# Attention pipeline regrouped into two-pair trips, with PSUM banks reassigned and the slot-clearing DMAs moved

A Trainium2 kernel in raw Bass, reviewed for correctness before it was run.

## The reference

~~~python
import numpy as np
import jax
import jax.numpy as jnp
def _softmax(x, axis=-1):
    return jax.nn.softmax(x, axis=axis)
def _gelu(x):
    return jax.nn.gelu(x, approximate=True)
def _silu(x):
    return jax.nn.silu(x)
def _sigmoid(x):
    return jax.nn.sigmoid(x)
def _layernorm(x, axis=-1, eps=1e-05):
    m = jnp.mean(x, axis=axis, keepdims=True)
    v = jnp.var(x, axis=axis, keepdims=True)
    return (x - m) / jnp.sqrt(v + eps)
def _scatter_add(tgt, idx, src, axis=0):
    return tgt.at[idx].add(src)
def _segment_sum(src, seg, n):
    return jax.ops.segment_sum(src, seg, n)
kernel_name = 'mk_early_fusion_d1_tok_img1024_r4_a6e3a4'
def setup_inputs(seed: int=0):
    np.random.seed(seed)
    _w = jnp.asarray
    def _rec_inputs():
        import jax
        import jax.numpy as jnp
        _rk = jax.random.key(seed)
        x = -0.00016672 + 0.999947 * jax.random.normal(jax.random.fold_in(_rk, 1), (32, 3, 96, 96), jnp.float32)
        txt = 0.00180885 + 1.15405 * jax.random.normal(jax.random.fold_in(_rk, 2), (32, 77, 256), jnp.float32)
        return (x, txt)
    x, txt = _rec_inputs()
    def _L0_tok_setup():
        import jax, jax.numpy as jnp
        import numpy as np
        PATCH = 16
        def _patchify(x, p):
            B, C, H, W = x.shape
            nh, nw = (H // p, W // p)
            x = x.reshape(B, C, nh, p, nw, p)
            x = x.transpose(0, 2, 4, 1, 3, 5)
            return x.reshape(B, nh * nw, C * p * p)
        key = jax.random.key(seed)
        k1, k2, k3, k4, k5 = jax.random.split(key, 5)
        B, C, H = (64, 3, 96)
        d_model = 256
        p = PATCH
        num_patches = (H // p) ** 2
        in_dim = p * p * C
        x = jax.random.normal(k1, (B, C, H, H), dtype=jnp.float32)
        bound = 1.0 / np.sqrt(in_dim)
        W = jax.random.uniform(k2, (d_model, in_dim), dtype=jnp.float32, minval=-bound, maxval=bound)
        b = jax.random.uniform(k3, (d_model,), dtype=jnp.float32, minval=-bound, maxval=bound)
        cls_token = jax.random.normal(k4, (1, 1, d_model), dtype=jnp.float32)
        pos_enc = jax.random.normal(k5, (1, num_patches + 1, d_model), dtype=jnp.float32)
        return {'x': x, 'W': W, 'b': b, 'cls_token': cls_token, 'pos_enc': pos_enc}
    _L0_tok_all = _L0_tok_setup()
    _L0_tok_in = {k: v for k, v in _L0_tok_all.items() if k in ('W', 'b', 'cls_token', 'pos_enc')}
    del _L0_tok_all
    def _L0_attn_setup():
        import jax, jax.numpy as jnp
        import numpy as np
        import math
        D_MODEL = 256
        D_K = 64
        D_V = 64
        N_HEADS = 16
        key = jax.random.key(seed)
        ks = jax.random.split(key, 5)
        std = 1.0 / math.sqrt(D_MODEL)
        x = jax.random.normal(ks[0], (2, 512, D_MODEL), dtype=jnp.float32)
        Wq = jax.random.normal(ks[1], (D_MODEL, N_HEADS * D_K), dtype=jnp.float32) * std
        Wk = jax.random.normal(ks[2], (D_MODEL, N_HEADS * D_K), dtype=jnp.float32) * std
        Wv = jax.random.normal(ks[3], (D_MODEL, N_HEADS * D_V), dtype=jnp.float32) * std
        Wo = jax.random.normal(ks[4], (N_HEADS * D_V, D_MODEL), dtype=jnp.float32) * std
        return {'x': x, 'Wq': Wq, 'Wk': Wk, 'Wv': Wv, 'Wo': Wo}
    _L0_attn_all = _L0_attn_setup()
    _L0_attn_in = {k: v for k, v in _L0_attn_all.items() if k in ('Wq', 'Wk', 'Wv', 'Wo')}
    del _L0_attn_all
    def _L0_ffn_setup():
        import math
        import jax, jax.numpy as jnp
        import numpy as np
        D_MODEL = 256
        D_HIDDEN = 1024
        N_EXPERTS = 8
        TOP_K = 2
        CAPACITY_FACTOR = 1.25
        key = jax.random.key(seed)
        ks = jax.random.split(key, 8)
        s = 0.02
        x = jax.random.normal(ks[0], (4, 512, D_MODEL), dtype=jnp.float32)
        router_w = jax.random.normal(ks[1], (D_MODEL, N_EXPERTS), dtype=jnp.float32) * s
        router_b = jnp.zeros((N_EXPERTS,), dtype=jnp.float32)
        w1 = jax.random.normal(ks[2], (N_EXPERTS, D_MODEL, D_HIDDEN), dtype=jnp.float32) * s
        b1 = jnp.zeros((N_EXPERTS, D_HIDDEN), dtype=jnp.float32)
        w2 = jax.random.normal(ks[3], (N_EXPERTS, D_HIDDEN, D_MODEL), dtype=jnp.float32) * s
        b2 = jnp.zeros((N_EXPERTS, D_MODEL), dtype=jnp.float32)
        return {'x': x, 'router_w': router_w, 'router_b': router_b, 'w1': w1, 'b1': b1, 'w2': w2, 'b2': b2}
    _L0_ffn_all = _L0_ffn_setup()
    _L0_ffn_in = {k: v for k, v in _L0_ffn_all.items() if k in ('router_w', 'router_b', 'w1', 'b1', 'w2', 'b2')}
    del _L0_ffn_all
    return {'x': x, 'txt': txt, 'L0_tok_W': _L0_tok_in['W'], 'L0_tok_b': _L0_tok_in['b'], 'L0_tok_cls_token': _L0_tok_in['cls_token'], 'L0_tok_pos_enc': _L0_tok_in['pos_enc'], 'L0_attn_Wq': _L0_attn_in['Wq'], 'L0_attn_Wk': _L0_attn_in['Wk'], 'L0_attn_Wv': _L0_attn_in['Wv'], 'L0_attn_Wo': _L0_attn_in['Wo'], 'L0_ffn_router_w': _L0_ffn_in['router_w'], 'L0_ffn_router_b': _L0_ffn_in['router_b'], 'L0_ffn_w1': _L0_ffn_in['w1'], 'L0_ffn_b1': _L0_ffn_in['b1'], 'L0_ffn_w2': _L0_ffn_in['w2'], 'L0_ffn_b2': _L0_ffn_in['b2']}
def reference(x, txt, L0_tok_W, L0_tok_b, L0_tok_cls_token, L0_tok_pos_enc, L0_attn_Wq, L0_attn_Wk, L0_attn_Wv, L0_attn_Wo, L0_ffn_router_w, L0_ffn_router_b, L0_ffn_w1, L0_ffn_b1, L0_ffn_w2, L0_ffn_b2):
    import jax
    import jax.numpy as jnp
    def _L0_tok_ref(x, W, b, cls_token, pos_enc):
        import jax, jax.numpy as jnp
        import numpy as np
        PATCH = 16
        def _patchify(x, p):
            B, C, H, W = x.shape
            nh, nw = (H // p, W // p)
            x = x.reshape(B, C, nh, p, nw, p)
            x = x.transpose(0, 2, 4, 1, 3, 5)
            return x.reshape(B, nh * nw, C * p * p)
        B = x.shape[0]
        patches = _patchify(x, PATCH)
        proj = jnp.einsum('bnf,df->bnd', patches, W) + b
        cls = jnp.broadcast_to(cls_token, (B, 1, cls_token.shape[-1]))
        out = jnp.concatenate([cls, proj], axis=1) + pos_enc
        return out
    def _L0_attn_ref(x, Wq, Wk, Wv, Wo):
        import jax, jax.numpy as jnp
        import numpy as np
        import math
        D_MODEL = 256
        D_K = 64
        D_V = 64
        N_HEADS = 16
        B, S, D = x.shape
        H, dk, dv = (N_HEADS, D_K, D_V)
        q = (x @ Wq).reshape(B, S, H, dk)
        k = (x @ Wk).reshape(B, S, H, dk)
        v = (x @ Wv).reshape(B, S, H, dv)
        scores = jnp.einsum('bqhd,bkhd->bhqk', q / math.sqrt(dk), k)
        causal = jnp.tril(jnp.ones((S, S), dtype=bool))
        scores = scores + jnp.where(causal, 0.0, -jnp.inf).astype(scores.dtype)
        attn = jax.nn.softmax(scores, axis=-1)
        out = jnp.einsum('bhqk,bkhd->bqhd', attn, v).reshape(B, S, H * dv)
        return x + out @ Wo
    def _L0_ffn_ref(x, router_w, router_b, w1, b1, w2, b2):
        import math
        import jax, jax.numpy as jnp
        import numpy as np
        D_MODEL = 256
        D_HIDDEN = 1024
        N_EXPERTS = 8
        TOP_K = 2
        CAPACITY_FACTOR = 1.25
        B, T, D = x.shape
        N = B * T
        E = N_EXPERTS
        capacity = max(1, math.ceil(N / E * CAPACITY_FACTOR))
        x_flat = x.reshape(N, D)
        logits = x_flat.astype(jnp.float32) @ router_w + router_b
        gates = jax.nn.softmax(logits, axis=-1)
        _, topk_idx = jax.lax.top_k(gates, TOP_K)
        expert_mask = jax.nn.one_hot(topk_idx, E, dtype=jnp.int32).sum(1)
        pos = jnp.cumsum(expert_mask, axis=0) - 1
        expert_mask = expert_mask * (pos < capacity)
        valid = expert_mask > 0
        pos_c = jnp.where(valid, pos, capacity)
        e_idx = jnp.broadcast_to(jnp.arange(E), (N, E))
        dispatched = x_flat[:, None, :] * valid[:, :, None].astype(x.dtype)
        buf = jnp.zeros((E, capacity + 1, D), x.dtype).at[e_idx.ravel(), pos_c.ravel()].add(dispatched.reshape(N * E, D))
        buf = buf[:, :capacity]
        h = jax.nn.gelu(jnp.einsum('ecd,edh->ech', buf, w1) + b1[:, None, :], approximate=False)
        out = jnp.einsum('ech,ehd->ecd', h, w2) + b2[:, None, :]
        pos_g = jnp.minimum(pos_c, capacity - 1)
        gathered = out[e_idx, pos_g]
        weights = (gates * valid).astype(x.dtype)
        y = jnp.einsum('ned,ne->nd', gathered, weights)
        return y.reshape(B, T, D)
    h = _L0_tok_ref(x, L0_tok_W, L0_tok_b, L0_tok_cls_token, L0_tok_pos_enc)
    h = jnp.concatenate([h, txt], axis=1)
    h = h + _L0_attn_ref(_layernorm(h, axis=-1), L0_attn_Wq, L0_attn_Wk, L0_attn_Wv, L0_attn_Wo)
    h = h + _L0_ffn_ref(_layernorm(h, axis=-1), L0_ffn_router_w, L0_ffn_router_b, L0_ffn_w1, L0_ffn_b1, L0_ffn_w2, L0_ffn_b2)
    return h
_drawn_inputs = setup_inputs
def setup_inputs(seed=0):
    import zlib
    import numpy as np
    out = dict(_drawn_inputs(seed))
    spreads = {'L0_ffn_router_b': (0.0, 0.8), 'L0_ffn_b1': (0.0, 0.8), 'L0_ffn_b2': (0.0, 0.8)}
    factors = {'L0_tok_b': 3.46, 'L0_ffn_router_w': 4.751, 'L0_ffn_w1': 5.834, 'L0_ffn_w2': 5.463}
    for name, (base, spread) in spreads.items():
        noise = np.random.default_rng([zlib.crc32(name.encode()), seed]).standard_normal(out[name].shape)
        drawn = base * np.exp(spread * noise) if base else spread * noise
        out[name] = jnp.asarray(drawn.astype(out[name].dtype))
    for name, factor in factors.items():
        out[name] = (out[name] * factor).astype(out[name].dtype)
    return out
~~~

## The kernel before

This version passed the check below.

Parts that the change does not touch are left out, as marked.

~~~python
from contextlib import ExitStack
import concourse.bass as bass
from concourse import mybir
F32 = mybir.dt.float32
F32R = mybir.dt.float32r
BF16 = mybir.dt.bfloat16
I32 = mybir.dt.int32
ALU = mybir.AluOpType
ACT = mybir.ActivationFunctionType
AX = mybir.AxisListType
B, CH, IMG = 32, 3, 96
PX = 16
NPS = IMG // PX
NP = NPS * NPS
TXT = 77
T = 1 + NP + TXT
D = 256
H, DK = 16, 64
HD = H * DK
E, HID = 8, 1024
TOPK = 2
CAP = -(-B * T * 5 // (4 * E))
EPS = 1e-5
SCALE = DK ** -0.5
NEG = -3.0e38
OUT_OF_RANGE = 16384.0
GB = 4
G = B // GB
GT = GB * T
KC = D // 128
HP = H // 2
PAIRS = HP * GB // 2
PR = CH * PX
HPX = PX // 2
ROW = 272
GATE0, ID = D, D + E
CT = CAP // T
MC = HID // 128
SPLIT_N = (288, CAP - 288)
FIRST_TILES = SPLIT_N[0] // T
SLOT_PARTS = ((0, 3), (3, CT - 3))
XJOBS = [(k, part) for part in SLOT_PARTS for k in range(KC)]
EB = 8
AHEAD = 2
ROUTE_PARTS = (2, 5, 5, 6, 5, 5)
ROUTE_STEPS = sum(ROUTE_PARTS)
CONSTS, SMALL = 9, 32
CLS = NP
PIX_ROWS = 16 * CH * GB // 2
assert CAP == CT * T and GT <= 512 and IMG == NPS * PX
def build(nc, x, txt, tokW, tok_b, cls_token, pos_enc, Wq, Wk, Wv, Wo,
          router_w, router_b, w1, b1, w2, b2, out, slots):
    ctx = ExitStack()
    with ctx:
        def sem(name):
            return ctx.enter_context(nc.semaphore(name))
# ... lines 57 to 155 left out
        hid_lo = place("hid_lo", [128, MC, CAP], F32R)
        gl = place("gl", [128, 4, SPLIT_N[0]])
        xs = [place(f"xs{i}", [T, CT, ROW]) for i in range(2)]
        xsT_hi = place("xsT_hi", [128, KC, CAP], F32R)
        xsT_lo = place("xsT_lo", [128, KC, CAP], F32R)
        gate = [place(f"gate{i}", [T, CT]) for i in range(2)]
        dest = [place(f"dest{i}", [T, CT], I32) for i in range(2)]
        ysum = place("ysum", [T, CT, D])
        yout = place("yout", [T, CT, D])
        assert used[0] <= nc.sbuf_usable_end, used[0]
        def psum(name):
            return ctx.enter_context(nc.psum_tensor(name, [128, 512], F32))
        bank = [psum(f"bank{i}") for i in range(3)]
        score_bank = [psum(f"score_bank{i}") for i in range(2)]
        pT_bank = psum("pT_bank")
        o_bank = [psum(f"o_bank{i}") for i in range(2)]
        ident_zero, ident_done = sem("ident_zero"), sem("ident_done")
        mask_zero, consts_done = sem("mask_zero"), sem("consts_done")
        fill_done, cls_made, cls_in, base_in = sem("fill_done"), sem("cls_made"), sem("cls_in"), sem("base_in")
        tokW_in, b1_in, small_in = sem("tokW_in"), sem("b1_in"), sem("small_in")
        wv_in, wq_in, wk_in, wo_in = (sem(f"w{n}_in") for n in ("v", "q", "k", "o"))
        wv_hi, wq_hi, wk_hi, wo_hi_done = (sem(f"w{n}_hi") for n in ("v", "q", "k", "o"))
        wv_lo, wq_lo, wk_lo, wo_lo_done = (sem(f"w{n}_lo") for n in ("v", "q", "k", "o"))
        rows_in = [sem(f"rows_in{i}") for i in range(2)]
        pix_in, first_in, text_in = sem("pix_in"), sem("first_in"), sem("text_in")
        embedded, embT_done, packed = sem("embedded"), sem("embT_done"), sem("packed")
        slots_cleared, out_set = sem("slots_cleared"), sem("out_set")
# ... lines 183 to 192 left out
        dispatched = sem("dispatched")
        b2_in, meta_done = sem("b2_in"), sem("meta_done")
        slots_in = [sem(f"slots_in{i}") for i in range(2)]
        w1_hi_done, w1_lo_done, w2_hi_done, w2_lo_done = (sem(n) for n in ("w1_hi_done", "w1_lo_done", "w2_hi_done", "w2_lo_done"))
        w1_in, w2_in = sem("w1_in"), sem("w2_in")
        e_filled, gelu_done, hid_hi_done, hid_done = (sem(n) for n in ("e_filled", "gelu_done", "hid_hi_done", "hid_done"))
        xs_hi, xs_done, y_done, gated, added = (sem(n) for n in ("xs_hi", "xs_done", "y_done", "gated", "added"))
        block = ctx.enter_context(nc.Block())
        START = ([("W", "d")] * 4 + [("E", "d")] * 2 + [("X", "ad")] * 2
                 + [("V", "a"), ("V", "d")] * GB + [("Q", "d"), ("K", "a"), ("Q", "d"), ("B", "d")])
        AT_E, AT_Y, AT_L, AT_X = 3, 8, 12, 13
        V_FIRST = {AT_X + 1: (0,), AT_X + 2: (1, 2), AT_X + 3: (3,)}
        V_SECOND = {PAIRS + 1: (0, 1), PAIRS + 2: (2, 3)}
        STATS2, MOMENTS2, NORM2 = {1: (0, 1), 2: (2, 3)}, 3, {5: (0, 1), 6: (2, 3)}
        STATS1, MOMENTS1, NORM1 = {7: (0, 1), 8: (2, 3)}, 8, {10: (0, 1), 11: (2, 3)}
        AT_RSTD1, AT_RSTD2 = 9, 4
        AT_PACK = 10
        ROUTE_AT = {AT_L + 3: 1, PAIRS: 2, PAIRS + 1: 3, PAIRS + 2: 4}
        LAST_QK = PAIRS - 3
        def next_qk(n):
            return "KQ"[n % 2], n // 2 + 1 + n % 2
        def body_jobs(first, last):
            jobs = []
            for n in range(PAIRS + 3):
                if n < LAST_QK:
# ... lines 218 to 235 left out
        START_JOBS = []
# ... lines 237 to 240 left out
        END_JOBS = [("Y", 0, "a"), ("Y", 1, "d"), ("L", 0, "d"), ("C", 0, "d")]
        FIRST, STEADY, LAST = body_jobs(True, False), body_jobs(False, False), body_jobs(False, True)
        def count(jobs, engine=None):
            return sum(1 for j in jobs if engine is None or engine in j[2])
        ALL_JOBS = START_JOBS + FIRST + STEADY * (G - 2) + LAST + END_JOBS
        class Jobs:
# ... lines 247 to 254 left out
            def index(self, name, k):
# ... lines 256 to 258 left out
                raise KeyError((name, k))
            def bank(self, name, k):
                return bank[self.index(name, k) % len(bank)]
            def total(self, i, engine=None):
                return count(self.seq[:i + 1], engine)
            def last_before(self, name, k):
                return max(i for i in range(self.at) if self.seq[i][:2] == (name, k))
            def filled(self, name, k):
                return self.total(self.index(name, k))
            def emptied(self, i):
                sems = {"a": act_drained, "d": dve_drained}
                return [(sems[e], self.total(i, e)) for e in self.seq[i][2]]
            def drained(self, name, k):
                return self.emptied(self.index(name, k))
            def bank_free(self, name, k):
                i = self.index(name, k) - len(bank)
                return self.emptied(i) if i >= 0 else []
        NF, NX = 2 * MC, len(XJOBS)
        ebanks = bank + score_bank + [pT_bank] + o_bank
        EXPERT_JOBS = [("S", 0, i) for i in range(NX)]
        for e_ in range(E):
            EXPERT_JOBS += [("H", e_, j) for j in range(NF)] + [("Y", e_, t) for t in range(AHEAD)]
            if e_ + 1 < E:
                EXPERT_JOBS += [("S", e_ + 1, i) for i in range(NX)]
            EXPERT_JOBS += [("Y", e_, t) for t in range(AHEAD, CT)]
        def ebank(name, e, k):
            return ebanks[EXPERT_JOBS.index((name, e, k)) % EB]
        def e_count(name, e, k):
            return EXPERT_JOBS.index((name, e, k)) + 1
        def ebank_free(name, e, k):
            i = EXPERT_JOBS.index((name, e, k)) - EB
# ... lines 290 to 292 left out
            return [{"H": (gelu_done, NF * f + n + 1), "S": (xs_done, NX * f + n + 1), "Y": (y_done, CT * f + n + 1)}[was]]
        def pair(g, n):
            return g * PAIRS + n
        def wait_all(eng, waits):
# ... lines 297 to 306 left out
        def _(sp):
            def load_pixels(g):
                for b in range(GB):
                    for c in range(CH):
                        src = x[GB * g + b, c].rearrange("(n r) w -> r n w", r=PX)
                        sp.dma_start(pix[2 * PX * c:2 * PX * (c + 1):2, b, :, :], src).then_inc(rows_in[b // 2] if g else first_in, 16)
                flat = pix[:, :, :, :].rearrange("p b n w -> p (b n w)")
                half = GB // 2 * NPS * IMG
                for i in range(2 if g else 0):
# ... lines 316 to 318 left out
                    sp.dma_start(flat[1:2 * PR:2, start:end], flat[0:2 * PR:2, start + HPX:end + HPX]).then_inc(pix_in, 16)
            def load_text(g):
                sp.dma_start(hraw[CLS + 1:T, :, :], txt[bass.ts(g, GB)].rearrange("b t d -> t b d")).then_inc(text_in, 16)
            def set_out(g):
# ... lines 323 to 330 left out
            sp.dma_start(base[:, :], pos_enc[0, 1:1 + NP, :]).then_inc(base_in, 16)
            sp.dma_start(brow[:, :], tok_b.rearrange("(o d) -> o d", o=1).broadcast_to([NP, D])).then_inc(base_in, 16)
            sp.dma_start(stage_b[:, :].rearrange("p (c n) -> p c n", c=KC), Wq.rearrange("(c p) n -> p c n", p=128)).then_inc(wq_in, 16)
            load_text(0)
            sp.wait_ge(cls_made, 2)
            sp.dma_start(hraw[CLS:CLS + 1, :, :], cls_row[:, 0:1, :].broadcast_to([1, GB, D])).then_inc(cls_in, 16)
            sp.dma_start(stage_c[:, :].rearrange("p (c n) -> p c n", c=KC), Wk.rearrange("(c p) n -> p c n", p=128)).then_inc(wk_in, 16)
            sp.dma_start(stage_d[:, :].rearrange("p (c n) -> p c n", c=HP), Wo.rearrange("(c p) n -> p c n", p=128)).then_inc(wo_in, 16)
            sp.dma_start(router_sb[:, :, :], router_w.rearrange("(c p) e -> p c e", p=128)).then_inc(small_in, 16)
            sp.dma_start(router_bb[:, :, :], router_b.rearrange("(o b e) -> o b e", o=1, b=1).broadcast_to([T, GB, E])).then_inc(small_in, 16)
            sp.wait_ge(packed, 1)
            load_pixels(1)
            sp.wait_ge(fill_done, 2)
            for e in range(E):
                sp.dma_start(slots[e * CAP:(e + 1) * CAP, :].rearrange("(t p) r -> p t r", p=T), fill[:, :, :]).then_inc(slots_cleared, 16)
            sp.dma_start(out[B * T:B * T + CAP, :].rearrange("(t p) r -> p t r", p=T), fill[:, :, 0:D]).then_inc(slots_cleared, 16)
            def body(g, first=False, last=False):
                jobs = Jobs(g)
                if g < G - 2:
                    sp.wait_ge(packed, g + 2)
                    load_pixels(g + 2)
                if not last:
                    sp.wait_ge(hx_done, 2 * g + 2)
                    load_text(g + 1)
                if not first:
                    wait_all(sp, jobs.emptied(jobs.last_before("O", 1)))
                    set_out(g - 1)
            body(0, first=True)
            for g in range(1, G - 2):
                body(g)
            body(G - 2)
            body(G - 1, last=True)
            jobs = Jobs(G - 1)
            wait_all(sp, jobs.drained("O", 1))
            set_out(G - 1)
            sp.wait_ge(wv_lo, 1)
            sp.wait_ge(wq_lo, 1)
            sp.wait_ge(slots_cleared, 16 * (E + 1))
            def load_w1(e):
                sp.dma_start(stage_a[:, :].rearrange("p (c n) -> p c n", c=KC), w1[bass.ds(e, 1)].rearrange("e (c p) n -> p (e c) n", p=128)).then_inc(w1_in, 16)
            def load_w2(e):
                sp.dma_start(stage_b[:, :].rearrange("p (c n) -> p c n", c=MC), w2[bass.ds(e, 1)].rearrange("e (c p) n -> p (e c) n", p=128)).then_inc(w2_in, 16)
            def load_slots(e):
                sp.dma_start(xs[e % 2][:, :, :], slots[e * CAP:(e + 1) * CAP, :].rearrange("(t p) r -> p t r", p=T)).then_inc(slots_in[e % 2], 16)
            jobs = Jobs("end")
            wait_all(sp, [(filled, jobs.filled("L", 0))])
            load_w1(0)
            load_w2(0)
# ... lines 379 to 393 left out
        def _(pool):
            def after(*waits):
                wait_all(pool, waits)
            pool.memset(ident[:, :], 0.0).then_inc(ident_zero, 1)
            pool.wait_ge(ident_zero, 1)
            pool.affine_select(out=ident[:, :], in_=ident[:, :], compare_op=ALU.not_equal, fill=1.0, base=0,
                               pattern=[[-1, 128]], channel_multiplier=1).then_inc(ident_done, 1)
            pool.memset(neg_half[:, :], -0.5).then_inc(consts_done, 1)
            pool.memset(mask[:, :], 0.0).then_inc(mask_zero, 1)
            pool.memset(upto[:, :], 1.0).then_inc(mask_zero, 1)
            pool.wait_ge(base_in, 64)
# ... lines 405 to 411 left out
            pool.iota(tokid[:, :], pattern=[[T, GB]], base=0, channel_multiplier=1,
                      allow_small_or_imprecise_dtypes=True).then_inc(tok_made, 1)
            pool.iota(io8[:, :, :], pattern=[[0, GB], [1, E]], base=-E, channel_multiplier=0,
                      allow_small_or_imprecise_dtypes=True).then_inc(consts_done, 1)
            pool.wait_ge(mask_zero, 2)
            pool.affine_select(out=mask[:, :], in_=mask[:, :], compare_op=ALU.is_ge, fill=NEG, base=0,
# ... lines 418 to 420 left out
            pool.wait_ge(mask_zero, 4)
            pool.memset(mask[:, CLS:CLS + 1], 0.0).then_inc(mask_zero, 1)
            pool.memset(upto[:, CLS:CLS + 1], 0.0).then_inc(mask_zero, 1)
            pool.wait_ge(mask_zero, 6)
# ... lines 425 to 439 left out
            def dispatch(k, i):
                after((routed, ROUTE_STEPS * (k + 1)), (slots_cleared, 16 * (E + 1)))
                b, j = divmod(i, TOPK)
                pool.indirect_dma_start(slots, bass.IndirectOffsetOnAxis(ap=slot[:, j, b:b + 1], axis=0),
                                        rows[k % 2][:, b, :], None, bounds_check=E * CAP - 1, oob_is_err=False).then_inc(dispatched, 16)
            pool.wait_ge(consts_done, CONSTS)
            rstd(0, vareps1, rstd1_done, ve1, rstd1)
# ... lines 447 to 451 left out
            def body(g, first=False, last=False):
                for n in range(PAIRS + 1):
# ... lines 454 to 459 left out
                    if n in (0, 1):
# ... lines 461 to 465 left out
                        b = slice(2 * n, 2 * n + 2)
                        pool.tensor_tensor(hx[:, b, :], hraw[:, b, :], xn[:, b, :], ALU.add).then_inc(hx_done, 1)
                    if n == AT_RSTD2 and not first:
                        rstd(g - 1, vareps2, rstd2_done, ve2, rstd2)
# ... lines 470 to 486 left out
            attention_over(pool)
            pool.wait_ge(slots_cleared, 16 * (E + 1))
            for e in range(E):
                add_results(e)
        @block.scalar
        def _(act):
# ... lines 493 to 498 left out
            def drain(jobs, name, k, dst, src, **kw):
                act.wait_ge(filled, jobs.filled(name, k))
                act.activation(dst, src, ACT.Copy, **kw).then_inc(act_drained, 1)
            def drain_x(jobs, k):
                drain(jobs, "X", k, xT_hi[:, k, :], jobs.bank("X", k)[:, 0:GT])
# ... lines 504 to 509 left out
            def pack(g):
# ... lines 511 to 515 left out
                act.activation(tok[:, :, :], pix[:, :, :, :].rearrange("p b n w -> p (b n w)").rearrange("p (t j) -> p j t", j=PX)[:, 0:HPX, :],
                               ACT.Copy).then_inc(packed, 1)
            def split_high(dst, stage, arrived, done):
                act.wait_ge(arrived, 16)
                act.activation(dst, stage, ACT.Copy).then_inc(done, 1)
            jobs = Jobs("start")
            pack(0)
# ... lines 523 to 537 left out
            def body(g, first=False, last=False):
                jobs = Jobs(g)
                for n in range(PAIRS + 3):
                    if 1 <= n <= LAST_QK and n % 2 == 1:
                        drain_k(jobs, n // 2 + 1)
                    if not first and n == AT_Y + 1:
                        drain_y(jobs)
                    if not last:
                        if n == AT_X:
                            for k in range(KC):
                                drain_x(jobs, k)
                        for b in V_FIRST.get(n - 1, ()):
                            drain_v(jobs, b)
                    if 3 <= n:
                        m = n - 3
                        c, b = m // 2, 2 * (m % 2)
                        if first and m == 0:
                            act.wait_ge(filled, len(START_JOBS))
                            act.wait_ge(wk_lo, 1)
                            act.wait_ge(wo_lo_done, 1)
                            act.wait_ge(cls_in, 16)
                        act.wait_ge(o_done, pair(g, m + 1))
                        act.activation(oT_hi[:, c, b * T:(b + 2) * T], o_bank[m % 2][:, 0:2 * T], ACT.Copy).then_inc(o_hi, 1)
                    if 2 <= n < PAIRS + 2:
                        m = n - 2
                        act.wait_ge(pT_done, pair(g, m + 1))
                        act.activation(pT[:, m % 2, :, :], pT_bank[0:T, 0:4 * T].rearrange("p (i q) -> p i q", i=4), ACT.Copy).then_inc(pT_copied, 1)
                    if n < PAIRS:
                        act.wait_ge(bias_done, pair(g, n + 1))
                        if not (first and n < 4):
                            act.wait_ge(pT_done, pair(g, n - 3))
                        for i in range(4):
                            a = act.activation(pr[:, n % 4, i, :], sm[:, n % 2, i, :], ACT.Exp, bias=nb[:, n % 2, i:i + 1],
                                               scale=SCALE, accum_out=rs[:, n % 4, i:i + 1])
                        a.then_inc(exp_done, 1)
                    if not first and n == AT_L + 2:
                        router_exp(g - 1)
                    if not last and n == AT_PACK and not (isinstance(g, int) and g == G - 2):
                        pack(g + 2)
# ... lines 577 to 585 left out
            def split_w1(e, k):
                if k == 0:
                    act.wait_ge(w1_in, 16 * (e + 1))
                c = slice(k % 2 * 512, k % 2 * 512 + 512)
                act.activation(w1_hi[:, k // 2, c], stage_a[:, :].rearrange("p (c n) -> p c n", c=KC)[:, k // 2, c], ACT.Copy).then_inc(w1_hi_done, 1)
            def split_w2(e, k):
                if k == 0:
                    act.wait_ge(w2_in, 16 * (e + 1))
                c = slice(2 * k, 2 * k + 2)
                act.activation(w2_hi[e % 2][:, c, :], stage_b[:, :].rearrange("p (c n) -> p c n", c=MC)[:, c, :], ACT.Copy).then_inc(w2_hi_done, 1)
            def drain_slots(e):
                for i, (k, (t0, nt)) in enumerate(XJOBS):
                    act.wait_ge(e_filled, e_count("S", e, i))
                    act.activation(xsT_hi[:, k, t0 * T:(t0 + nt) * T], ebank("S", e, i)[:, 0:nt * T], ACT.Copy).then_inc(xs_hi, 1)
            def first_layer(e):
                for j in range(NF):
# ... lines 602 to 609 left out
            def gate_results(e, t):
                act.wait_ge(y_done, CT * e + t + 1)
                if t == 0 and e > 0:
                    act.wait_ge(added, 16 * CT * e)
                act.activation(yout[:, t, :], ysum[:, t, :], ACT.Copy, scale=gate[e % 2][:, t:t + 1]).then_inc(gated, 1)
            attention_over(act)
            for k in range(4):
# ... lines 617 to 634 left out
        def _(dve):
            def split_low(lo, whole, hi, done):
                dve.tensor_tensor(lo, whole, hi.bitcast(F32), ALU.subtract).then_inc(done, 1)
            def drain(jobs, name, k, dst, src):
                dve.wait_ge(filled, jobs.filled(name, k))
                dve.tensor_copy(dst, src).then_inc(dve_drained, 1)
            def drain_x(jobs, k):
                dve.wait_ge(filled, jobs.filled("X", k))
                dve.wait_ge(act_drained, jobs.total(jobs.index("X", k), "a"))
                split_low(xT_lo[:, k, :], jobs.bank("X", k)[:, 0:GT], xT_hi[:, k, :], dve_drained)
# ... lines 645 to 648 left out
            def drain_o(jobs, g, k):
                dve.wait_ge(filled, jobs.filled("O", k))
                if not (isinstance(g, int) and g == 0):
                    dve.wait_ge(out_set, 48 * g)
# ... lines 653 to 712 left out
            def route(jobs, k, part):
# ... lines 714 to 720 left out
                if part == 0:
                    dve.wait_ge(filled, jobs.filled("L", 0))
                    dve.tensor_tensor(lg[:, :, :], jobs.bank("L", 0)[0:T, 0:GB * E].rearrange("p (b e) -> p b e", e=E),
                                      router_bb[:, :, :], ALU.add).then_inc(dve_drained, 1)
# ... lines 725 to 761 left out
                if part == 5:
                    dve.wait_ge(filled, jobs.filled("C", 0))
                    if k > 0:
                        dve.wait_ge(dispatched, 16 * TOPK * GB * k)
# ... lines 766 to 783 left out
            def body(g, first=False, last=False):
                jobs = Jobs(g)
                for n in range(PAIRS + 3):
# ... lines 787 to 790 left out
                    if not last and n == AT_E + 1:
                        dve.wait_ge(hx_done, 2 * g + 2)
                        for i in range(2):
                            drain_e(jobs, i)
                    if not first and n == AT_Y + 1:
                        drain(jobs, "Y", 1, x2T[:, 1, :], jobs.bank("Y", 1)[:, 0:GT])
                    if not first and n == AT_L + 1:
                        route(jobs, g - 1, 0)
                    if not last and n == AT_X:
                        for k in range(KC):
                            drain_x(jobs, k)
                    if n < PAIRS:
                        dve.wait_ge(scores_done, 2 * pair(g, n + 1))
                        for i in range(4):
                            m = dve.tensor_tensor_reduce(sm[:, n % 2, i, :], score_bank[i % 2][0:T, i // 2 * T:(i // 2 + 1) * T], mask[:, :],
                                                         1.0, NEG, ALU.add, ALU.max, mx[:, n % 2, i:i + 1])
                        m.then_inc(max_done, 1)
                        dve.wait_ge(max_done, pair(g, n + 1))
                        dve.tensor_scalar(nb[:, n % 2, :], mx[:, n % 2, :], -SCALE, None, ALU.mult).then_inc(bias_done, 1)
                    if 1 <= n <= PAIRS:
                        dve.wait_ge(exp_done, pair(g, n))
                        dve.reciprocal(rc[:, (n - 1) % 4, :], rs[:, (n - 1) % 4, :]).then_inc(recip_done, 1)
                    if 3 <= n:
                        m = n - 3
                        c, b = m // 2, 2 * (m % 2)
                        dve.wait_ge(o_hi, pair(g, m + 1))
                        split_low(oT_lo[:, c, b * T:(b + 2) * T], o_bank[m % 2][:, 0:2 * T], oT_hi[:, c, b * T:(b + 2) * T], o_lo)
                    if not first:
                        for b in STATS2.get(n, ()):
                            statistics(b, h2, st2, stats2)
                        if n == MOMENTS2:
                            moments(g - 1, st2, mv2, stats2, moments2)
                            vareps(g - 1, mv2, ve2, moments2, vareps2)
                        for b in NORM2.get(n, ()):
                            normalise_rows(g - 1, b)
                        if n in ROUTE_AT:
                            route(jobs, g - 1, ROUTE_AT[n])
                    if not last:
                        if n == min(STATS1):
                            dve.wait_ge(text_in, 16 * (g + 2))
                            dve.wait_ge(dve_drained, jobs.drained("E", 1)[0][1])
                        for b in STATS1.get(n, ()):
                            statistics(b, hraw, st1, stats1)
                        if n == MOMENTS1:
                            moments(g + 1, st1, mv1, stats1, moments1)
                            vareps(g + 1, mv1, ve1, moments1, vareps1)
                        if n in NORM1:
                            dve.wait_ge(rstd1_done, g + 2)
                            dve.wait_ge(hx_done, 2 * g + 2)
                        for b in NORM1.get(n, ()):
                            normalise(b, xn[:, b, :], hraw[:, b, :], mv1, rstd1, xn_done)
                        for b in V_SECOND.get(n, ()):
                            drain_v(jobs, b)
                if not last and not (isinstance(g, int) and g == G - 2):
                    drain_embedded(g + 2)
                if not first:
                    route(jobs, g - 1, 5)
                for k in range(2):
                    drain_o(jobs, g, k)
                    if last:
                        dve.wait_ge(dve_drained, jobs.total(jobs.index("O", k), "d"))
                        for b in (2 * k, 2 * k + 1):
                            statistics(b, h2, st2, stats2)
                if not last:
# ... lines 855 to 922 left out
        def _(pe):
# ... lines 924 to 926 left out
            def embed(g):
                pe.wait_ge(packed, g + 1)
                if g >= 2:
                    pe.wait_ge(max_done, pair(g - 1, 0))
                elif g == 1:
                    pe.wait_ge(embT_done, 1)
                for k in range(KC):
                    for j in range(HPX):
# ... lines 935 to 937 left out
            def transpose_patches(jobs, g):
                pe.wait_ge(embT_done, g + 1)
                for i in range(2):
                    dst = claim(jobs, "E", i)
                    for b in (2 * i, 2 * i + 1):
                        for k in range(KC):
                            o = b % 2 * D + k * 128
                            m = pe.transpose(dst[0:NP, o:o + 128], embT[:, k, b * NP:(b + 1) * NP], ident[:, :])
                    m.then_inc(filled, 1)
            def transpose_tokens(jobs, name, src, k, each=None):
                dst = claim(jobs, name, k)
                for b in range(GB):
                    if each is not None:
                        pe.wait_ge(each, b + 1)
                    m = pe.transpose(dst[:, b * T:(b + 1) * T], src[:, b, k * 128:(k + 1) * 128], ident[0:T, 0:T])
                m.then_inc(filled, 1)
            def project(jobs, name, c):
                dst = claim(jobs, name, c)[:, 0:GT]
                col = (0 if name == "Q" else HD) + c * 128
                for k in range(KC):
                    m = halves(dst, (wqkv_hi[:, k, col:col + 128], wqkv_lo[:, k, col:col + 128]),
                               (xT_hi[:, k, :], xT_lo[:, k, :]), k == 0, k == KC - 1, pe)
                m.then_inc(filled, 1)
            def project_v(jobs, i):
                b, half = divmod(i, 2)
# ... lines 963 to 968 left out
                for k in range(KC):
                    m = halves(dst, (xT_hi[:, k, b * T:(b + 1) * T], xT_lo[:, k, b * T:(b + 1) * T]),
                               (wqkv_hi[:, k, col:col + 512], wqkv_lo[:, k, col:col + 512]), k == 0, k == KC - 1, pe)
                m.then_inc(filled, 1)
            def project_o(jobs, i):
                dst = claim(jobs, "O", i)
                for b in (2 * i, 2 * i + 1):
                    for c in range(HP):
                        m = halves(dst[0:T, (b % 2) * D:(b % 2 + 1) * D],
                                   (oT_hi[:, c, b * T:(b + 1) * T], oT_lo[:, c, b * T:(b + 1) * T]),
                                   (wo_hi[:, c, :], wo_lo[:, c, :]), c == 0, c == HP - 1, pe)
                m.then_inc(filled, 1)
            jobs = Jobs("start")
            pe.wait_ge(ident_done, 1)
            pe.wait_ge(tokW_in, 16)
            for k in range(4):
                dst = claim(jobs, "W", k)
                for j in (2 * k, 2 * k + 1):
                    for dc in range(KC):
                        src = tok_raw[:, dc, :].rearrange("p (r j) -> p j r", j=HPX)[:, j]
                        o = (j % 2) * D + dc * 128
                        m = pe.transpose(dst[0:2 * PR, o:o + 128], src, ident[:, :])
                m.then_inc(filled, 1)
            wait_all(pe, jobs.drained("W", 3))
            embed(0)
# ... lines 994 to 1001 left out
            project(jobs, "Q", 0)
            pe.wait_ge(wk_lo, 1)
            project(jobs, "K", 0)
            project(jobs, "Q", 1)
            pe.wait_ge(b1_in, 16)
            dst = claim(jobs, "B", 0)
            pe.transpose(dst[:, 0:E * MC], b1_raw[:, :], ident[0:E * MC, 0:E * MC]).then_inc(filled, 1)
            pe.wait_ge(consts_done, CONSTS)
            pe.wait_ge(small_in, SMALL)
            def scores(g, n, jobs, first):
                c, b0 = n // 2, 2 * (n % 2)
                if b0 == 0:
                    wait_all(pe, jobs.emptied(jobs.last_before("K", 0) if c == 0 else jobs.index("K", c)))
                    wait_all(pe, jobs.emptied(jobs.last_before("Q", c) if c < 2 else jobs.index("Q", c)))
                if n == 0 and g < G - 1:
                    pe.wait_ge(embT_done, g + 2)
                else:
                    pe.wait_ge(max_done, pair(g, n))
                for b in range(2):
                    tokens = slice((b0 + b) * T, (b0 + b + 1) * T)
                    for h in range(2):
                        head = slice(h * DK, (h + 1) * DK)
                        m = pe.matmul(score_bank[h][0:T, b * T:(b + 1) * T], qT[head, c % 2, tokens], kT[head, c % 2, tokens], start=True, stop=True)
                        if b == 1:
                            m.then_inc(scores_done, 1)
            def transpose_probs(g, n, first):
                pe.wait_ge(normed, pair(g, n + 1))
                if not (first and n < 1):
                    pe.wait_ge(pT_copied, pair(g, n))
                for i in range(4):
                    m = pe.transpose(pT_bank[0:T, i * T:(i + 1) * T], pr[:, n % 4, i, :], ident[0:T, 0:T])
                m.then_inc(pT_done, 1)
            def weigh_values(g, n, first):
                c, b0 = n // 2, 2 * (n % 2)
                pe.wait_ge(pT_copied, pair(g, n + 1))
                if not (first and n < 2):
                    pe.wait_ge(o_lo, pair(g, n - 1))
                for b in range(2):
                    for h in range(2):
                        v0 = (2 * c + h) * DK
                        m = pe.matmul(o_bank[n % 2][h * DK:(h + 1) * DK, b * T:(b + 1) * T], vv[:, b0 + b, v0:v0 + DK], pT[:, n % 2, 2 * b + h, :],
                                      start=True, stop=True)
                m.then_inc(o_done, 1)
            def logits(jobs):
                if jobs.index("Y", 1) + len(bank) > jobs.index("L", 0):
# ... lines 1047 to 1050 left out
                for b in range(GB):
                    for c in range(KC):
                        m = pe.matmul(dst[0:T, b * E:(b + 1) * E], x2T[:, c, b * T:(b + 1) * T], router_sb[:, c, :], start=(c == 0), stop=(c == KC - 1))
                m.then_inc(filled, 1)
            def count_places(jobs, k):
                pe.wait_ge(routed, ROUTE_STEPS * k + sum(ROUTE_PARTS[:5]))
                dst = claim(jobs, "C", 0)[0:T, 0:GB * E]
                pe.matmul(dst, upto[:, :], chosen[:, :, :], start=True, stop=False)
                pe.matmul(dst, ones[:, :], before[:, 0:GB, :], start=False, stop=True).then_inc(filled, 1)
            def body(g, first=False, last=False):
                jobs = Jobs(g)
                for k in (2 * GB - 2, 2 * GB - 1):
                    wait_all(pe, jobs.emptied(jobs.last_before("V", k)))
                for n in range(PAIRS + 3):
                    if not last and n == AT_X:
                        pe.wait_ge(xn_done, GB * (g + 2))
                        for k in range(KC):
                            transpose_tokens(jobs, "X", xn, k)
                    if n < PAIRS:
                        scores(g, n, jobs, first)
                    if 3 <= n:
                        weigh_values(g, n - 3, first)
                    if 2 <= n < PAIRS + 2:
                        transpose_probs(g, n - 2, first)
                    if n < LAST_QK:
                        project(jobs, *next_qk(n))
                    if not last:
                        if n == AT_E:
                            transpose_patches(jobs, g + 1)
                    if not first:
                        if n == AT_Y:
                            pe.wait_ge(xn2_done, GB * g)
                            for k in range(KC):
                                transpose_tokens(jobs, "Y", rows[(g - 1) % 2], k)
# ... lines 1085 to 1095 left out
                if first:
                    pe.wait_ge(wo_lo_done, 1)
                pe.wait_ge(o_lo, pair(g, PAIRS))
                for k in range(2):
                    project_o(jobs, k)
# ... lines 1101 to 1125 left out
            def first_layer(e):
                pe.wait_ge(w1_lo_done, 4 * (e + 1))
                for j in range(NF):
                    if j in (0, MC):
                        pe.wait_ge(xs_done, NX * e + (KC if j == 0 else NX))
                    i, m_ = divmod(j, MC)
                    dst = e_claim("H", e, j)
# ... lines 1133 to 1137 left out
            def second_layer(e, t):
                if t in (0, FIRST_TILES):
                    pe.wait_ge(hid_done, NF * e + (MC if t == 0 else NF))
                dst = e_claim("Y", e, t)
                for m_ in range(MC):
# ... lines 1143 to 1153 left out
_INS = ["x", "txt", "L0_tok_W", "L0_tok_b", "L0_tok_cls_token", "L0_tok_pos_enc", "L0_attn_Wq", "L0_attn_Wk",
        "L0_attn_Wv", "L0_attn_Wo", "L0_ffn_router_w", "L0_ffn_router_b", "L0_ffn_w1", "L0_ffn_b1", "L0_ffn_w2",
        "L0_ffn_b2"]
def kernel(**inputs):
# ... lines 1158 to 1162 left out
    for name in _INS:
        a = np.ascontiguousarray(inputs[name])
        arrays[f"in_{name}_dram"] = a
        args.append(nc.dram_tensor(f"in_{name}_dram", a.shape, mybir.dt.from_np(a.dtype), kind="ExternalInput").ap())
    out = nc.dram_tensor("out_dram", (B * T + CAP, D), F32, kind="ExternalOutput").ap()
    slots = nc.dram_tensor("slots_dram", (E * CAP, ROW), F32).ap()
# ... lines 1169 to 1172 left out
~~~

## The change

Scores and value products are now issued for two pairs at a time on even trips, so the tensor engine changes task less often and the two score banks hold all four batch blocks. One rotating work bank is given to the transposed probabilities, which become double buffered. The second-half V drains move to the last trip to suit the later value products. On the sync queue, the next group's text load, `load_text(g + 1)`, goes ahead of `load_pixels(g + 2)`, and slot clearing moves into the first group.

~~~diff
--- before.py
+++ after.py
@@ -164,11 +164,11 @@
         yout = place("yout", [T, CT, D])
         assert used[0] <= nc.sbuf_usable_end, used[0]
         def psum(name):
             return ctx.enter_context(nc.psum_tensor(name, [128, 512], F32))
-        bank = [psum(f"bank{i}") for i in range(3)]
+        bank = [psum(f"bank{i}") for i in range(2)]
         score_bank = [psum(f"score_bank{i}") for i in range(2)]
-        pT_bank = psum("pT_bank")
+        pT_bank = [psum(f"pT_bank{i}") for i in range(2)]
         o_bank = [psum(f"o_bank{i}") for i in range(2)]
         ident_zero, ident_done = sem("ident_zero"), sem("ident_done")
         mask_zero, consts_done = sem("mask_zero"), sem("consts_done")
         fill_done, cls_made, cls_in, base_in = sem("fill_done"), sem("cls_made"), sem("cls_in"), sem("base_in")
@@ -201,9 +201,9 @@
         START = ([("W", "d")] * 4 + [("E", "d")] * 2 + [("X", "ad")] * 2
                  + [("V", "a"), ("V", "d")] * GB + [("Q", "d"), ("K", "a"), ("Q", "d"), ("B", "d")])
         AT_E, AT_Y, AT_L, AT_X = 3, 8, 12, 13
         V_FIRST = {AT_X + 1: (0,), AT_X + 2: (1, 2), AT_X + 3: (3,)}
-        V_SECOND = {PAIRS + 1: (0, 1), PAIRS + 2: (2, 3)}
+        V_SECOND, V_DRAINED = {PAIRS + 1: (0, 1), PAIRS + 2: (2, 3)}, {PAIRS + 2: (0, 1, 2, 3)}
         STATS2, MOMENTS2, NORM2 = {1: (0, 1), 2: (2, 3)}, 3, {5: (0, 1), 6: (2, 3)}
         STATS1, MOMENTS1, NORM1 = {7: (0, 1), 8: (2, 3)}, 8, {10: (0, 1), 11: (2, 3)}
         AT_RSTD1, AT_RSTD2 = 9, 4
         AT_PACK = 10
@@ -273,9 +273,9 @@
             def bank_free(self, name, k):
                 i = self.index(name, k) - len(bank)
                 return self.emptied(i) if i >= 0 else []
         NF, NX = 2 * MC, len(XJOBS)
-        ebanks = bank + score_bank + [pT_bank] + o_bank
+        ebanks = bank + score_bank + pT_bank + o_bank
         EXPERT_JOBS = [("S", 0, i) for i in range(NX)]
         for e_ in range(E):
             EXPERT_JOBS += [("H", e_, j) for j in range(NF)] + [("Y", e_, t) for t in range(AHEAD)]
             if e_ + 1 < E:
@@ -339,20 +339,23 @@
             sp.dma_start(router_sb[:, :, :], router_w.rearrange("(c p) e -> p c e", p=128)).then_inc(small_in, 16)
             sp.dma_start(router_bb[:, :, :], router_b.rearrange("(o b e) -> o b e", o=1, b=1).broadcast_to([T, GB, E])).then_inc(small_in, 16)
             sp.wait_ge(packed, 1)
             load_pixels(1)
-            sp.wait_ge(fill_done, 2)
-            for e in range(E):
-                sp.dma_start(slots[e * CAP:(e + 1) * CAP, :].rearrange("(t p) r -> p t r", p=T), fill[:, :, :]).then_inc(slots_cleared, 16)
-            sp.dma_start(out[B * T:B * T + CAP, :].rearrange("(t p) r -> p t r", p=T), fill[:, :, 0:D]).then_inc(slots_cleared, 16)
+            def clear_slots():
+                sp.wait_ge(fill_done, 2)
+                for e in range(E):
+                    sp.dma_start(slots[e * CAP:(e + 1) * CAP, :].rearrange("(t p) r -> p t r", p=T), fill[:, :, :]).then_inc(slots_cleared, 16)
+                sp.dma_start(out[B * T:B * T + CAP, :].rearrange("(t p) r -> p t r", p=T), fill[:, :, 0:D]).then_inc(slots_cleared, 16)
             def body(g, first=False, last=False):
                 jobs = Jobs(g)
+                if not last:
+                    sp.wait_ge(hx_done, 2 * g + 2)
+                    load_text(g + 1)
                 if g < G - 2:
                     sp.wait_ge(packed, g + 2)
                     load_pixels(g + 2)
-                if not last:
-                    sp.wait_ge(hx_done, 2 * g + 2)
-                    load_text(g + 1)
+                if first:
+                    clear_slots()
                 if not first:
                     wait_all(sp, jobs.emptied(jobs.last_before("O", 1)))
                     set_out(g - 1)
             body(0, first=True)
@@ -547,22 +550,23 @@
                             for k in range(KC):
                                 drain_x(jobs, k)
                         for b in V_FIRST.get(n - 1, ()):
                             drain_v(jobs, b)
-                    if 3 <= n:
-                        m = n - 3
-                        c, b = m // 2, 2 * (m % 2)
-                        if first and m == 0:
-                            act.wait_ge(filled, len(START_JOBS))
-                            act.wait_ge(wk_lo, 1)
-                            act.wait_ge(wo_lo_done, 1)
-                            act.wait_ge(cls_in, 16)
-                        act.wait_ge(o_done, pair(g, m + 1))
-                        act.activation(oT_hi[:, c, b * T:(b + 2) * T], o_bank[m % 2][:, 0:2 * T], ACT.Copy).then_inc(o_hi, 1)
+                    if first and n == 4:
+                        act.wait_ge(filled, len(START_JOBS))
+                        act.wait_ge(wk_lo, 1)
+                        act.wait_ge(wo_lo_done, 1)
+                        act.wait_ge(cls_in, 16)
+                    if n % 2 == 0:
+                        for m in (n - 4, n - 3):
+                            if 0 <= m:
+                                c, b = m // 2, 2 * (m % 2)
+                                act.wait_ge(o_done, pair(g, m + 1))
+                                act.activation(oT_hi[:, c, b * T:(b + 2) * T], o_bank[m % 2][:, 0:2 * T], ACT.Copy).then_inc(o_hi, 1)
                     if 2 <= n < PAIRS + 2:
                         m = n - 2
                         act.wait_ge(pT_done, pair(g, m + 1))
-                        act.activation(pT[:, m % 2, :, :], pT_bank[0:T, 0:4 * T].rearrange("p (i q) -> p i q", i=4), ACT.Copy).then_inc(pT_copied, 1)
+                        act.activation(pT[:, m % 2, :, :], pT_bank[m % 2][0:T, 0:4 * T].rearrange("p (i q) -> p i q", i=4), ACT.Copy).then_inc(pT_copied, 1)
                     if n < PAIRS:
                         act.wait_ge(bias_done, pair(g, n + 1))
                         if not (first and n < 4):
                             act.wait_ge(pT_done, pair(g, n - 3))
@@ -799,23 +803,24 @@
                     if not last and n == AT_X:
                         for k in range(KC):
                             drain_x(jobs, k)
                     if n < PAIRS:
-                        dve.wait_ge(scores_done, 2 * pair(g, n + 1))
+                        dve.wait_ge(scores_done, 2 * pair(g, n + 2 - n % 2))
                         for i in range(4):
-                            m = dve.tensor_tensor_reduce(sm[:, n % 2, i, :], score_bank[i % 2][0:T, i // 2 * T:(i // 2 + 1) * T], mask[:, :],
+                            m = dve.tensor_tensor_reduce(sm[:, n % 2, i, :], score_bank[i % 2][0:T, (2 * (n % 2) + i // 2) * T:(2 * (n % 2) + i // 2 + 1) * T], mask[:, :],
                                                          1.0, NEG, ALU.add, ALU.max, mx[:, n % 2, i:i + 1])
                         m.then_inc(max_done, 1)
                         dve.wait_ge(max_done, pair(g, n + 1))
                         dve.tensor_scalar(nb[:, n % 2, :], mx[:, n % 2, :], -SCALE, None, ALU.mult).then_inc(bias_done, 1)
                     if 1 <= n <= PAIRS:
                         dve.wait_ge(exp_done, pair(g, n))
                         dve.reciprocal(rc[:, (n - 1) % 4, :], rs[:, (n - 1) % 4, :]).then_inc(recip_done, 1)
-                    if 3 <= n:
-                        m = n - 3
-                        c, b = m // 2, 2 * (m % 2)
-                        dve.wait_ge(o_hi, pair(g, m + 1))
-                        split_low(oT_lo[:, c, b * T:(b + 2) * T], o_bank[m % 2][:, 0:2 * T], oT_hi[:, c, b * T:(b + 2) * T], o_lo)
+                    if n % 2 == 0:
+                        for m in (n - 4, n - 3):
+                            if 0 <= m:
+                                c, b = m // 2, 2 * (m % 2)
+                                dve.wait_ge(o_hi, pair(g, m + 1))
+                                split_low(oT_lo[:, c, b * T:(b + 2) * T], o_bank[m % 2][:, 0:2 * T], oT_hi[:, c, b * T:(b + 2) * T], o_lo)
                     if not first:
                         for b in STATS2.get(n, ()):
                             statistics(b, h2, st2, stats2)
                         if n == MOMENTS2:
@@ -838,9 +843,9 @@
                             dve.wait_ge(rstd1_done, g + 2)
                             dve.wait_ge(hx_done, 2 * g + 2)
                         for b in NORM1.get(n, ()):
                             normalise(b, xn[:, b, :], hraw[:, b, :], mv1, rstd1, xn_done)
-                        for b in V_SECOND.get(n, ()):
+                        for b in V_DRAINED.get(n, ()):
                             drain_v(jobs, b)
                 if not last and not (isinstance(g, int) and g == G - 2):
                     drain_embedded(g + 2)
                 if not first:
@@ -1012,25 +1017,25 @@
                 c, b0 = n // 2, 2 * (n % 2)
                 if b0 == 0:
                     wait_all(pe, jobs.emptied(jobs.last_before("K", 0) if c == 0 else jobs.index("K", c)))
                     wait_all(pe, jobs.emptied(jobs.last_before("Q", c) if c < 2 else jobs.index("Q", c)))
-                if n == 0 and g < G - 1:
-                    pe.wait_ge(embT_done, g + 2)
-                else:
-                    pe.wait_ge(max_done, pair(g, n))
+                    if n == 0 and g < G - 1:
+                        pe.wait_ge(embT_done, g + 2)
+                    else:
+                        pe.wait_ge(max_done, pair(g, n))
                 for b in range(2):
                     tokens = slice((b0 + b) * T, (b0 + b + 1) * T)
                     for h in range(2):
                         head = slice(h * DK, (h + 1) * DK)
-                        m = pe.matmul(score_bank[h][0:T, b * T:(b + 1) * T], qT[head, c % 2, tokens], kT[head, c % 2, tokens], start=True, stop=True)
+                        m = pe.matmul(score_bank[h][0:T, tokens], qT[head, c % 2, tokens], kT[head, c % 2, tokens], start=True, stop=True)
                         if b == 1:
                             m.then_inc(scores_done, 1)
             def transpose_probs(g, n, first):
                 pe.wait_ge(normed, pair(g, n + 1))
-                if not (first and n < 1):
-                    pe.wait_ge(pT_copied, pair(g, n))
+                if not (first and n < 2):
+                    pe.wait_ge(pT_copied, pair(g, n - 1))
                 for i in range(4):
-                    m = pe.transpose(pT_bank[0:T, i * T:(i + 1) * T], pr[:, n % 4, i, :], ident[0:T, 0:T])
+                    m = pe.transpose(pT_bank[n % 2][0:T, i * T:(i + 1) * T], pr[:, n % 4, i, :], ident[0:T, 0:T])
                 m.then_inc(pT_done, 1)
             def weigh_values(g, n, first):
                 c, b0 = n // 2, 2 * (n % 2)
                 pe.wait_ge(pT_copied, pair(g, n + 1))
@@ -1065,12 +1070,15 @@
                     if not last and n == AT_X:
                         pe.wait_ge(xn_done, GB * (g + 2))
                         for k in range(KC):
                             transpose_tokens(jobs, "X", xn, k)
-                    if n < PAIRS:
-                        scores(g, n, jobs, first)
-                    if 3 <= n:
-                        weigh_values(g, n - 3, first)
+                    if n % 2 == 0:
+                        for m in (n, n + 1):
+                            if m < PAIRS:
+                                scores(g, m, jobs, first)
+                        for m in (n - 4, n - 3):
+                            if 0 <= m:
+                                weigh_values(g, m, first)
                     if 2 <= n < PAIRS + 2:
                         transpose_probs(g, n - 2, first)
                     if n < LAST_QK:
                         project(jobs, *next_qk(n))
~~~

## The check

The check is the build for the chip, then a run in the instruction-level simulator with its race detector on. The run must end, and the outputs must be finite and agree with the reference within bounds. The ways it can end:

A. it passes
B. a data race: two accesses to the same memory (SBUF, PSUM or DRAM) that nothing orders, a PSUM bank conflict among them
C. a semaphore race: a wait that different increments can meet, or an increment or clear that is not ordered with a wait and can change what the wait sees
D. deadlock or hang: instructions wait on each other for ever, whether the build finds the cycle, the simulator stops, or the run times out
E. NaN or inf turns up in an output or on the way
F. wrong values: finite, but they differ from the reference by more than the check allows
G. a read of memory that was never written or still holds another tile's data, or an access out of bounds
H. the build refuses the kernel: no space, an operand or instruction that the hardware rules do not allow, or a check of the builder such as low-precision accumulation
I. the chip stops the program with an error

## The review, before the run

Constants: T=114, PAIRS=16, trips n=0..18. Hidden lines are assumed to keep the order that the visible code implies.

**PSUM budget.** 2+2+2+2 is eight banks. `ebanks` still has `EB`=8 entries. A score row uses 4·114=456 of 512 columns.

**Score banks.**
- PE writes pairs n and n+1 on even n, after `max_done >= pair(g, n)`, or `embT_done` at n=0.
- Each `scores` call adds 2 to `scores_done`. DVE waits for `2 * pair(g, n + 2 - n % 2)`, so both pairs are complete before any read. For n=14 and n=15 this is pair 16, which is reached.
- Read columns `(2 * (n % 2) + i // 2) * T` match the written `tokens`.
- `start=True` clears written-bits, not data. The old code already put two blocks in one bank.
- h=0 and h=1 are different row tiles but keep separate banks.

**qT/kT.** Both pairs of a trip share c, so the waits under `b0 == 0` cover them. Q2 replaces `qT[0]` after scores 0 and 1 have run at n=0.

**pT_bank.** Transpose m waits for `pT_copied >= pair(g, m-1)`, which means copy m-2 is finished. That is the same bank's last user, across groups as well. Only first-group m=0,1 skip the wait.

**pT in SBUF.** ACT writes slot m%2 on trip m+2.
- Even n: it has just waited for products n-4 and n-3.
- Odd n: product n-4 was waited for on trip n-1.

**o_bank and oT.** n=4..18 covers m=0..15. Product m waits for `o_lo >= pair(g, m-1)`, which frees its bank. DVE follows ACT through `o_hi`. The first-group guards on `oT_hi` move to n=4, where its first write now is.

**vv.** Products 14 and 15 now run at PE n=18, after V1 and V3 are projected at n=17. Draining V1 at DVE n=17 would overwrite vv still to be read. `V_DRAINED` puts all four drains at n=18, behind the `o_hi` wait for m=15. The chain is PE `o_done`, ACT `o_hi`, DVE write. The first half is last read by product 7 at n=10, and V0 is projected at n=14.

**Two rotating banks (least trust).** Job i now needs job i-2 drained. The tight spots are:
- n=3: E1 needs Q3, drained at the head of DVE n=4. DVE n=3 needs only scores from PE n=2 and exp 2, so there is no cycle.
- n=8: Y0 needs Q5 (DVE n=8). Y1 needs K5 (ACT n=9). ACT n=8 needs only scores, products and the transpose, which PE issues before Y.
- n=12: L needs Q7 (DVE n=12).
- n=13: X0 needs K7, drained first by ACT on that trip. X1 needs L, drained by `route(…, 0)` before `drain_x`.
- n=15..17: V4 needs V0 (ACT 15), V6 needs V2 (ACT 16), V1 needs V4 (ACT 16), V3 needs V6 (ACT 17).
- n=18: V5 and V7 need V1 and V3. DVE first needs products 14 and 15, which PE issues before V5.
- Tail: C needs V5, O0 needs V7, O1 needs C. DVE takes `route(…, 5)` before `drain_o`. The hidden block before `project_o` fits C there.
- Next Q0, K0, Q1 and K1 need O0, O1, Q0 and K0, all drained without later PE work.
- START: alternating V drains stay on their own engine, and B needs K0 from ACT.

Drain order per engine still matches job order, so the counts mean what `emptied` assumes. Inside a group's trips logits remain safe, since Q6 and K6 claim Y0's and Y1's banks before L.

**Sync queue.** `hx_done` comes from Pool trips 0 and 1, long before ACT needs pixels at `AT_PACK`=10. `clear_slots` runs once, in group 0. Dispatch still waits for the full 144, and its first routing ends in group 1. A hidden alias of `fill` would already need `slots_cleared`.

**Numerics.** The arithmetic, shapes and dtypes are unchanged.

Chances: A 86%, B 4%, C 1%, D 5%, E 0.5%, F 1.5%, G 0.5%, H 1%, I 0.5%.

Forecast: A

## The result

The version passed the check. It also gave the right result on a Trainium2 chip.

## Why

**Score banks.** Pairs n and n+1 now share both banks, pair n in columns 0 to 227 and pair n+1 in 228 to 455. PE issues both on an even trip. DVE reads neither until `dve.wait_ge(scores_done, 2 * pair(g, n + 2 - n % 2))`. Each `scores` call adds two, so n=14 and n=15 both wait for the sixteenth pair. Inside a group the next writes wait for `pe.wait_ge(max_done, pair(g, n))`; at n=0 of every group but the last the wait is `pe.wait_ge(embT_done, g + 2)`.

Keeping the old `pair(g, n + 1)` would have let DVE read pair n while PE still wrote pair n+1 into the same bank. Distinct columns would not help: the Trainium skill's page "PSUM — Partial Sum Buffer" counts a collision per bank and quadrant. Not run.

**vv.** `V_SECOND` still sets when PE projects the second halves, while `V_DRAINED` sets when DVE writes them into `vv`. Products 14 and 15 run on PE trip 18 and read the second half of `vv`. The drains now sit on DVE trip 18, after `dve.wait_ge(o_hi, pair(g, m + 1))` for m=15. ACT raises `o_hi` only after `o_done`, so the products are finished. Draining on trip 17, as before, could have overwritten batches 0 and 1 before product 14 read them. Not run.

**Transposed probabilities.** `pe.wait_ge(pT_copied, pair(g, n - 1))` proves copy n-2 finished, which is the last user of `pT_bank[n % 2]`. At n=0 of a later group the value is 16g-1, so copy 14 of the group before is done, and that copy used bank 0. In SBUF, ACT writes `pT[:, m % 2]` on trip m+2. For m from 2 on, product m-2 has been waited for on that trip or the one before, because the `o_done` waits stand ahead of the copy; for m=0 and 1 of a later group the slot's last products were waited for on trip 18 of the group before.

**Output banks.** Product m waits for `pe.wait_ge(o_lo, pair(g, n - 1))`, that is, for the low split of product m-2 in the same bank. From trip 6 on, the splits that both products of an even trip need come from the even trip before; at trip 4 of a later group they come from trip 18 of the group before.

**Two rotating banks.** Each job now needs the job two back drained.
- Trip 3: E1 stands after Q3 on PE. By the visible trip pattern, Q3 is drained at the head of DVE trip 4. DVE trip 3 needs scores from PE trip 2 and the exponentials of pair 2, so no cycle forms.
- Trip 8: Y1 waits for K5, which ACT drains on trip 9. From PE, ACT trip 8 needs scores (through DVE's bias), products and a transpose, which PE issues ahead of Y.
- Trip 18: V5 and V7 wait for V1 and V3. DVE drains these after products 14 and 15. The visible order issues those products early in the trip.

**Group tail.** With three banks O1 needed V7 drained. With two, in a group that has C, O1 needs C drained, if the job order ends V5, V7, C, O0, O1. In groups 1 to G - 3, DVE runs `drain_embedded(g + 2)` before `route(jobs, g - 1, 5)`, which empties C. There PE must therefore issue the matching embed before O1. Its place is in lines left out; the pass shows only that no hang arose.

**Sync queue.** `clear_slots` is called once, under `if first`, and gives nine increments of 16, the `16 * (E + 1)` that dispatch awaits.

The passing run found no fault in the version as a whole. It does not test any single wait by its removal, and the claims on left-out lines remain inferred.

## On a chip

This version did run on a Trainium2 chip and gave the right result, so nothing is left open for that run. In general a simulator pass fixes one set of timings. The skill's PSUM page says two TensorE writes from different row tiles into one bank and quadrant can collide or give silently wrong sums; here the code keeps the two heads in `score_bank[h]`, and whether the simulator would catch such a write is not shown.

## The review in hindsight

The forecast was right. The deciding step was to walk the rotating jobs with a distance of two and name, for each tight spot, the engine and trip that drains the earlier job, while checking that the drain needs nothing PE issues later. The `V_DRAINED` and `scores_done` steps closed the two data hazards with numbers.

One real gap stands in the tail: "Tail: C needs V5, O0 needs V7, O1 needs C. DVE takes `route(…, 5)` before `drain_o`." The review did not mention that `drain_embedded(g + 2)` stands before `route(jobs, g - 1, 5)` on DVE. In groups 1 to G - 3, if the jobs end in the order the review took, O1 thus gained a dependence on the embed of a later group, which it did not have with three banks. The visible DVE code shows this order; where PE issues that embed is in lines left out, so the review could not have closed it but could have named it.

## What to carry to other kernels

When a rotating pool of banks shrinks, recompute for every job which earlier job must be drained. Then list everything the draining engine does before that drain, for each item may be a new dependence on the waiter. When work on one engine moves to a later trip, check that every overwrite of its operands still waits for it. When two blocks come to share a PSUM bank, check that a reader on another engine waits for both writes and that the next write waits for the readers, because conflicts go by bank and quadrant, not by column.
